# Layer-norm centring and the second bf16 residual subtraction moved from VectorE to GpSimd in the two-layer GNN kernel

A Trainium2 kernel in raw Bass, reviewed for correctness before it was run.

## The reference

~~~python
import numpy as np
import jax
import jax.numpy as jnp
def _softmax(x, axis=-1):
    return jax.nn.softmax(x, axis=axis)
def _gelu(x):
    return jax.nn.gelu(x, approximate=True)
def _silu(x):
    return jax.nn.silu(x)
def _sigmoid(x):
    return jax.nn.sigmoid(x)
def _layernorm(x, axis=-1, eps=1e-05):
    m = jnp.mean(x, axis=axis, keepdims=True)
    v = jnp.var(x, axis=axis, keepdims=True)
    return (x - m) / jnp.sqrt(v + eps)
def _scatter_add(tgt, idx, src, axis=0):
    return tgt.at[idx].add(src)
def _segment_sum(src, seg, n):
    return jax.ops.segment_sum(src, seg, n)
kernel_name = 'mk_gnn_preln_d2_gnn_r8_7b52c6'
def setup_inputs(seed: int=0):
    np.random.seed(seed)
    _w = jnp.asarray
    def _rec_inputs():
        import jax
        import jax.numpy as jnp
        _gk = jax.random.key(seed)
        x = -0.000202 + 1 * jax.random.normal(jax.random.fold_in(_gk, 1), (6250, 128), jnp.float32)
        src = jax.random.randint(jax.random.fold_in(_gk, 2), (100000,), 0, 6250, jnp.int32)
        dst = jnp.minimum((6250 * jax.random.uniform(jax.random.fold_in(_gk, 3), (100000,)) ** 2.0).astype(jnp.int32), 49999)
        _o = jnp.argsort(dst, stable=True)
        src = src[_o]
        dst = dst[_o]
        edge_attr_128 = -4.21973e-05 + 0.999841 * jax.random.normal(jax.random.fold_in(_gk, 11), (100000, 128), jnp.float32)
        return (x, src, dst, edge_attr_128)
    x, src, dst, edge_attr_128 = _rec_inputs()
    def _L0_gnn_setup():
        import jax, jax.numpy as jnp
        import numpy as np
        N = 6250
        E = 100000
        F_IN = 128
        H = 128
        def _sage_conv(x, src, dst, W_nbr, W_root, b):
            msgs = x[src]
            summed = jax.ops.segment_sum(msgs, dst, num_segments=N)
            deg = jax.ops.segment_sum(jnp.ones((src.shape[0], 1), x.dtype), dst, num_segments=N)
            agg = summed / jnp.maximum(deg, 1.0)
            return agg @ W_nbr + x @ W_root + b
        key = jax.random.key(seed)
        ks = jax.random.split(key, 8)
        s = 1.0 / np.sqrt(F_IN)
        sh = 1.0 / np.sqrt(H)
        return {'x': jax.random.normal(ks[0], (N, F_IN), dtype=jnp.float32), 'edge_index': jax.random.randint(ks[1], (2, E), 0, N, dtype=jnp.int64), 'W1_nbr': jax.random.normal(ks[2], (F_IN, H), dtype=jnp.float32) * s, 'W1_root': jax.random.normal(ks[3], (F_IN, H), dtype=jnp.float32) * s, 'b1': jnp.zeros((H,), dtype=jnp.float32), 'W2_nbr': jax.random.normal(ks[4], (H, H), dtype=jnp.float32) * sh, 'W2_root': jax.random.normal(ks[5], (H, H), dtype=jnp.float32) * sh, 'b2': jnp.zeros((H,), dtype=jnp.float32)}
    _L0_gnn_all = _L0_gnn_setup()
    _L0_gnn_in = {k: v for k, v in _L0_gnn_all.items() if k in ('W1_nbr', 'W1_root', 'b1', 'W2_nbr', 'W2_root', 'b2')}
    del _L0_gnn_all
    def _L1_gnn_setup():
        import jax, jax.numpy as jnp
        import numpy as np
        BN_EPS = 1e-05
        key = jax.random.key(seed)
        k1, k2, k3, k4 = jax.random.split(key, 4)
        N, E, H, ED = (12500, 75000, 128, 128)
        node_feats = jax.random.normal(k1, (N, H), dtype=jnp.float32)
        edge_feats = jax.random.normal(k2, (E, ED), dtype=jnp.float32)
        W = jax.random.normal(k3, (2 * H, 2 * H + ED), dtype=jnp.float32) * 0.05
        b = jnp.zeros((2 * H,), dtype=jnp.float32)
        gamma = jnp.ones((2 * H,), dtype=jnp.float32)
        beta = jnp.zeros((2 * H,), dtype=jnp.float32)
        edge_index = jax.random.randint(k4, (2, E), 0, N, dtype=jnp.int64)
        return {'node_feats': node_feats, 'edge_feats': edge_feats, 'W': W, 'b': b, 'gamma': gamma, 'beta': beta, 'edge_index': edge_index}
    _L1_gnn_all = _L1_gnn_setup()
    _L1_gnn_in = {k: v for k, v in _L1_gnn_all.items() if k in ('W', 'b', 'gamma', 'beta')}
    del _L1_gnn_all
    return {'x': x, 'src': src, 'dst': dst, 'edge_attr_128': edge_attr_128, 'L0_gnn_W1_nbr': _L0_gnn_in['W1_nbr'], 'L0_gnn_W1_root': _L0_gnn_in['W1_root'], 'L0_gnn_b1': _L0_gnn_in['b1'], 'L0_gnn_W2_nbr': _L0_gnn_in['W2_nbr'], 'L0_gnn_W2_root': _L0_gnn_in['W2_root'], 'L0_gnn_b2': _L0_gnn_in['b2'], 'L1_gnn_W': _L1_gnn_in['W'], 'L1_gnn_b': _L1_gnn_in['b'], 'L1_gnn_gamma': _L1_gnn_in['gamma'], 'L1_gnn_beta': _L1_gnn_in['beta']}
def reference(x, src, dst, edge_attr_128, L0_gnn_W1_nbr, L0_gnn_W1_root, L0_gnn_b1, L0_gnn_W2_nbr, L0_gnn_W2_root, L0_gnn_b2, L1_gnn_W, L1_gnn_b, L1_gnn_gamma, L1_gnn_beta):
    import jax
    import jax.numpy as jnp
    def _L0_gnn_ref(x, edge_index, W1_nbr, W1_root, b1, W2_nbr, W2_root, b2):
        import jax, jax.numpy as jnp
        import numpy as np
        N = 6250
        E = 100000
        F_IN = 128
        H = 128
        def _sage_conv(x, src, dst, W_nbr, W_root, b):
            msgs = x[src]
            summed = jax.ops.segment_sum(msgs, dst, num_segments=N)
            deg = jax.ops.segment_sum(jnp.ones((src.shape[0], 1), x.dtype), dst, num_segments=N)
            agg = summed / jnp.maximum(deg, 1.0)
            return agg @ W_nbr + x @ W_root + b
        src, dst = (edge_index[0], edge_index[1])
        h = jax.nn.relu(_sage_conv(x, src, dst, W1_nbr, W1_root, b1))
        out = _sage_conv(h, src, dst, W2_nbr, W2_root, b2)
        return out
    def _L1_gnn_ref(node_feats, edge_feats, W, b, gamma, beta, edge_index):
        import jax, jax.numpy as jnp
        import numpy as np
        BN_EPS = 1e-05
        H = node_feats.shape[1]
        src = edge_index[0]
        dst = edge_index[1]
        z = jnp.concatenate([node_feats[src], node_feats[dst], edge_feats], axis=1)
        z = z @ W.T + b
        mean = jnp.mean(z, axis=0)
        var = jnp.mean(jnp.square(z - mean), axis=0)
        z = (z - mean) * jax.lax.rsqrt(var + BN_EPS) * gamma + beta
        msg = jax.nn.sigmoid(z[:, :H]) * jax.nn.softplus(z[:, H:])
        agg = jnp.zeros_like(node_feats).at[src].add(msg)
        return node_feats + agg
    edge_index = jnp.stack([src, dst])
    h = jnp.maximum(_layernorm(x, axis=-1), 0.0)
    x = x + _L0_gnn_ref(h, edge_index, L0_gnn_W1_nbr, L0_gnn_W1_root, L0_gnn_b1, L0_gnn_W2_nbr, L0_gnn_W2_root, L0_gnn_b2)
    h = jnp.maximum(_layernorm(x, axis=-1), 0.0)
    x = x + _L1_gnn_ref(h, edge_attr_128, L1_gnn_W, L1_gnn_b, L1_gnn_gamma, L1_gnn_beta, edge_index)
    return x
_drawn_inputs = setup_inputs
def setup_inputs(seed=0):
    import zlib
    import numpy as np
    out = dict(_drawn_inputs(seed))
    spreads = {'L0_gnn_b1': (0.0, 0.316),
     'L0_gnn_b2': (0.0, 0.305),
     'L1_gnn_b': (0.0, 0.8),
     'L1_gnn_gamma': (1.0, 0.2),
     'L1_gnn_beta': (0.0, 0.1)}
    factors = {}
    for name, (base, spread) in spreads.items():
        noise = np.random.default_rng([zlib.crc32(name.encode()), seed]).standard_normal(out[name].shape)
        drawn = base * np.exp(spread * noise) if base else spread * noise
        out[name] = jnp.asarray(drawn.astype(out[name].dtype))
    for name, factor in factors.items():
        out[name] = (out[name] * factor).astype(out[name].dtype)
    return out
~~~

## The kernel before

This version passed the check below.

Parts that the change does not touch are left out, as marked.

~~~python
import concourse.bass as bass
from concourse import mybir
from contextlib import ExitStack
def build_gnn(nc, x, src_cols, dst_cols, src_rows, dst_rows, edge_t, w1n, w1r, w2n, w2r, b1, b2,
              wab, wc, lb, gamma_beta, out, edges):
    F32, BF16, I32, I16 = mybir.dt.float32, mybir.dt.bfloat16, mybir.dt.int32, mybir.dt.int16
    ALU = mybir.AluOpType
    ACT = mybir.ActivationFunctionType
    AX = mybir.AxisListType
    ds = bass.ds
    P = 128
    NP, F = x.shape
    NT = NP // P
    NB = 7
    NI = NT // NB
    GT = 4
    GE = GT * P
    NG = edge_t.shape[0]
    TILES = NG * GT
    E = edges
    SL = 4
    ITER = NG // SL
    ACC_OF = [n % 5 for n in range(SL * GT - 1)] + [5]
    ACCS = max(ACC_OF) + 1
    H2 = 2 * F
    F3 = 3 * F
    EPS = 1e-5
    SUBS = [(0, 3), (3, 5), (5, 7)]
    CH = len(SUBS) * NI
    assert NI * NB == NT and ITER * SL == NG and NG % 4 == 0 and NT == ITER
    HALF = NG // 2
    ctx = ExitStack()
    with ctx:
        def sb(name, shape, dt=F32):
            return ctx.enter_context(nc.sbuf_tensor(name, shape, dt))
        def dram(name, shape, dt=F32):
            return nc.dram_tensor(name, shape, dt).ap()
        def sem(name):
            return ctx.enter_context(nc.semaphore(name))
# ... lines 40 to 46 left out
        X = sb("X", [P, NT, F])
        H = sb("H", [P, NT, F])
        Q = sb("Q", [P, 3, NT, H2], BF16)
# ... lines 50 to 55 left out
        WAB = sb("WAB", [P, 2 * H2])
        WC = sb("WC", [P, H2])
        B1, B2 = sb("B1", [P, F]), sb("B2", [P, F])
        LB = sb("LB", [P, 2])
        GB = sb("GB", [P, 4])
# ... lines 61 to 74 left out
        ARENA = 11776
        arena = sb("arena", [P, ARENA])
        q_space = Q[:].rearrange("p a b c -> p (a b c)").bitcast(F32)
        def carve(space, at, *shape, dt=F32):
            n = 1
            for d in shape:
                n *= d
            w = n if dt in (F32, I32) else n // 2
            assert at + w <= space.shape[1], (at, w)
            v = space[:, at:at + w]
# ... lines 85 to 91 left out
        AGG, _ = carve(arena, 0, NT, F + 1)
# ... lines 93 to 108 left out
        gw_i, a = carve(q_space, a, 2, dt=I32)
        zero, a = carve(q_space, a, F)
        stat, a = carve(q_space, a, 6, NT)
        o_s, a = carve(q_space, a, 2, NB * F)
        rest, a = carve(q_space, a, 3, NB * F)
        parts, _ = carve(q_space, a, 5, NB * F3, dt=BF16)
        a = a + 3 * NB * F3 // 2
        rows, a = carve(q_space, a, SL * GT, F3, dt=BF16)
        onehot, a = carve(q_space, a, 2, GE, dt=BF16)
        s16, a = carve(q_space, a, 2, GE, dt=I16)
        junk, a = carve(q_space, a, 2, P)
        hs, a = carve(q_space, a, F)
        hst, a = carve(q_space, a, F)
        zin, a = carve(q_space, 0, SL, 2 * GE)
        soft, a = carve(q_space, a, SL, 2 * GE)
        s16b, a = carve(q_space, a, SL, GE, dt=I16)
        msg_t, a = carve(q_space, a, 2, GE)
        msg, a = carve(q_space, a, 2, GE)
        same, a = carve(q_space, a, 2, GE)
        drow, a = carve(q_space, a, SL, GE)
        fin, a = carve(q_space, 0, 3, ACCS * NB * F)
        PS = ctx.enter_context(nc.psum_tensor("PS", [P, 8, 512], F32))
        ps_agg = PS[:, 0, 0:F + 1]
        def banks(n):
            return PS[:, n:n + 2, :].rearrange("p a b -> p (a b)")[:, 0:NB * F]
        def bc(ap, n):
            return ap.unsqueeze(2).to_broadcast([ap.shape[0], ap.shape[1], n])
        def rep(ap, n):
            return ap.unsqueeze(1).to_broadcast([ap.shape[0], n, ap.shape[1]])
        class Sems:
            pass
        def ring(name, n):
            return [sem(f"{name}{k}") for k in range(n)]
        def split_sems(k, name):
            k.source = sem(f"{name}_source")
            k.part, k.rest = ring(f"{name}_part", 3), ring(f"{name}_rest", 2)
            k.stored = ring(f"{name}_stored", 5)
        def norm_sems(k, name):
            k.centred, k.squared = sem(f"{name}_centred"), sem(f"{name}_squared")
            k.squares_used = sem(f"{name}_squares_used")
            k.var, k.root = sem(f"{name}_var"), sem(f"{name}_root")
        in_idx, in_x, in_w = sem("in_idx"), ring("in_x", NI), sem("in_w")
        iota_done, consts = sem("iota_done"), sem("consts")
        natural_ready = sem("natural_ready")
        natural_stored, words_in = sem("natural_stored"), sem("words_in")
        zero_ready, acc_zeroed = sem("zero_ready"), sem("acc_zeroed")
        wait_done = sem("wait_done")
        floats_ready = sem("floats_ready")
        chain = sem("dve_chain")
        ln = Sems()
        split_sems(ln, "ln")
        norm_sems(ln, "ln")
        agg_zeroed = sem("agg_zeroed")
        idx_ready, rows_landed = ring("idx_ready", SL), ring("rows_landed", SL)
        conv, node = [], []
        for c in range(2):
            k = Sems()
            k.onehot_ready, k.sum_ready = sem(f"conv{c}_onehot_ready"), sem(f"conv{c}_sum_ready")
            k.sum_added, k.counted = sem(f"conv{c}_sum_added"), sem(f"conv{c}_counted")
            k.s16_landed = ring(f"conv{c}_s16_landed", 2)
            k.group_done, k.finished = sem(f"conv{c}_group_done"), sem(f"conv{c}_finished")
            conv.append(k)
            n = Sems()
            n.product = sem(f"node{c}_product")
            if c == 0:
                split_sems(n, "node0")
            else:
                norm_sems(n, "node1")
                n.x_ready, n.h_ready, n.stored = sem("node1_x_ready"), sem("node1_h_ready"), sem("node1_stored")
            n.root_staged, n.root_turned = sem(f"root{c}_staged"), sem(f"root{c}_turned")
            n.root_lhs, n.root_product, n.root_done = (
                sem(f"root{c}_lhs"), sem(f"root{c}_product"), sem(f"root{c}_done"))
            node.append(n)
        pq = Sems()
        pq.turned, pq.evicted, pq.product = sem("pq_turned"), sem("pq_evicted"), sem("pq_product")
        pq.p_ready, pq.p_stored = sem("pq_p_ready"), ring("pq_p_stored", 2)
        pq.part, pq.rest = ring("pq_part", 3), ring("pq_rest", 2)
        p1 = Sems()
        p1.oht_ready, p1.oht_used, p1.evicted = sem("pass1_oht_ready"), sem("pass1_oht_used"), sem("pass1_evicted")
# ... lines 188 to 231 left out
        def back(i, s, n):
            i, s = (i, s - n) if s >= n else (i - 1, s - n + SL)
            if isinstance(i, int) and not 0 <= i < ITER:
                return None
            return i, s
        def rows_of(tab, i):
# ... lines 238 to 242 left out
        def square(tab, g):
            return tab[ds(g, 1)].rearrange("a p e -> (a p) e")
        def node_tiles(t, i):
            return t[:, i * NB:(i + 1) * NB, :].rearrange("p a b -> p (a b)")
        def as_tiles(ap):
            return ap.rearrange("p (a b) -> p a b", b=F)
        def part(i, j):
            return parts[:, i % 5, :].rearrange("p (a b) -> p a b", b=F3)[:, :, j * F:(j + 1) * F]
        def pq_tiles(c):
# ... lines 252 to 266 left out
        def _(sp):
# ... lines 268 to 286 left out
            def store_parts(k, tab):
                for i in range(NI):
                    sp.wait_ge(k.part[2], i + 1)
                    sp.dma_start(rows_of(tab, i), parts[:, i % 5, :].rearrange("p (j f) -> p j f", f=F3)
                                 ).then_inc(k.stored[i % 5], 16)
            def load_src(c):
                with sp.Fori(0, ITER) as i:
# ... lines 294 to 297 left out
                    if c == 0:
                        zero_rows(i)
            store_parts(ln, h_tab[0])
            sp.wait_ge(zero_ready, 1)
            for k in range(ACCS):
                sp.dma_start(acc_tab[k][NP:NP + P, :], zero).then_inc(acc_zeroed, 16)
            load_src(0)
            store_parts(node[0], h_tab[1])
            load_src(1)
            for i in range(NI):
                sp.wait_ge(node[1].x_ready, i + 1)
                sp.dma_start(rows_of(acc_tab[0], i), X[:, i * NB:(i + 1) * NB, :]).then_inc(node[1].stored, 16)
            for i in range(NI + 1):
                if i < NI:
                    sp.wait_ge(node[1].h_ready, i + 1)
                    sp.dma_start(rows_of(acc_tab[1], i), H[:, i * NB:(i + 1) * NB, :]).then_inc(node[1].stored, 16)
                if i >= 1:
                    sp.wait_ge(pq.p_ready, len(SUBS) * i)
# ... lines 316 to 320 left out
            all_stored(sp, pq.p_stored)
            sp.wait_ge(pq.part[2], CH)
            sp.sem_inc(p1.z_free, 2)
            for s in range(SL):
                load_edges(s, s)
            def edges_in_z_out(i, s):
                g, q, n = i * SL + s, s % 2, i * 2 + s // 2
                if not (isinstance(i, int) and i == ITER - 1):
                    sp.wait_ge(p1.done, g + SL + 1)
                    load_edges(g + SL, s)
# ... lines 331 to 347 left out
                    g = i * SL + s
                    sp.wait_ge(p2.soft_ready, g + 1)
                    sp.wait_ge(p2.same_ready, g + 1)
                    sp.dma_start(zin[:, s, :], square(z_tab, g)).then_inc(p2.z_in[s], 16)
                    sp.dma_start(s16b[:, s, :], row16(src16_tab, g)).then_inc(p2.z_in[s], 16)
            def store_out(i):
                q = i % 3
                sp.wait_ge(fin_step, (ACCS - 1) * (i + 1))
                sp.dma_start(runs_of(out, i), fin[:, q, 0:NB * F]).then_inc(fin_out[q], 16)
            for k in range(ACCS):
                sp.wait_ge(p2.scattered[k], 16 * ITER * ACC_OF.count(k))
            for i in range(NI):
                q = i % 3
                if i >= 3:
                    sp.wait_ge(fin_out[q], 16 * (i // 3))
                for k in range(ACCS):
                    sp.dma_start(fin[:, q, k * NB * F:(k + 1) * NB * F], runs_of(acc_tab[k], i)).then_inc(fin_in[q], 16)
                if i >= 1:
                    store_out(i - 1)
            store_out(NI - 1)
            all_stored(sp, fin_out)
        @block.gpsimd
        def _(pool):
            nc.gpsimd.iota(iota_i[:], pattern=[[1, F]], base=0, channel_multiplier=0).then_inc(iota_done, 1)
            nc.gpsimd.iota(win_i[:, 0, :], pattern=[[-P, NT]], base=0, channel_multiplier=0).then_inc(iota_done, 1)
            nc.gpsimd.iota(win_i[:, 1, :], pattern=[[P, NT]], base=0, channel_multiplier=1).then_inc(iota_done, 1)
            nc.gpsimd.memset(zero, 0.0).then_inc(zero_ready, 1)
            nc.gpsimd.memset(ones[:], 1.0)
            nc.gpsimd.memset(ones_bf[:], 1.0)
            nc.gpsimd.memset(AGG, 0.0).then_inc(agg_zeroed, 1)
            def gather_all(n, table, buf, width):
                with pool.Fori(0, ITER) as i:
                    for s in range(SL):
                        pool.wait_ge(idx_ready[s], i + (n * ITER + 1))
                        pool.sem_inc(wait_done, 1)
                        for t in range(s * GT, s * GT + GT):
                            nc.gpsimd.indirect_dma_start(buf[:, t, 0:width], None, table,
                                                         bass.IndirectOffsetOnAxis(idx_slot[:, t:t + 1], 0)
                                                         ).then_inc(rows_landed[s], 16)
            all_stored(pool, ln.stored)
            gather_all(0, h_tab[0], rows, F3)
            pool.wait_ge(node[0].part[0], NI)
            nc.gpsimd.memset(AGG, 0.0).then_inc(agg_zeroed, 1)
            all_stored(pool, node[0].stored)
            gather_all(1, h_tab[1], rows, F3)
            all_stored(pool, pq.p_stored)
            gather_all(2, p_tab, prow, H2)
            def scatter(i, s):
                g = i * SL + s
                pool.wait_ge(p2.drow_ready, g + 3)
                if s == 1 and not isinstance(i, int):
                    pool.wait_ge(p2.scattered[ACCS - 1], i * 16)
                for k in range(GT):
                    n = s * GT + k
                    acc = ACC_OF[n]
                    before = ACC_OF[:n].count(acc)
                    if not isinstance(i, int) or before:
                        pool.wait_ge(p2.scattered[acc], (i * ACC_OF.count(acc) + before) * 16)
                    pool.sem_inc(p2.drow_free if k == GT - 1 else wait_done, 1)
                    nc.gpsimd.indirect_dma_start(acc_tab[acc], bass.IndirectOffsetOnAxis(idx_slot[:, n:n + 1], 0),
                                                 drow[:, s, k * F:(k + 1) * F], None,
                                                 compute_op=ALU.add).then_inc(p2.scattered[acc], 16)
            pool.wait_ge(node[1].stored, 16 * 2 * NI)
            pool.sem_inc(p2.drow_free, SL - 2)
            for s in range(SL):
                scatter(0, s)
            with pool.Fori(1, ITER) as i:
                for s in range(SL):
                    scatter(i, s)
        @block.scalar
        def _(act):
            act.wait_ge(in_idx, 64)
            nc.scalar.copy(dr16[0:HALF], dr_i[0:HALF]).then_inc(natural_ready, 1)
            nc.scalar.copy(sr16[0:HALF], sr_i[0:HALF]).then_inc(natural_ready, 1)
            nc.scalar.copy(src_f[:], src_i[:])
            nc.scalar.copy(dst_f[:], dst_i).then_inc(floats_ready, 1)
            def put_idx(table, g, s, signal):
                return nc.scalar.copy(idx_slot[:, s * GT:(s + 1) * GT], table[:, ds(g * GT, GT)]).then_inc(signal, 1)
            def squares(k):
                for i in range(NI):
                    act.wait_ge(k.centred, i + 1)
                    if i >= 2:
                        act.wait_ge(k.squares_used, i - 1)
                    nc.scalar.activation(o_s[:, i % 2, :], node_tiles(H, i), ACT.Square).then_inc(k.squared, 1)
                act.wait_ge(k.var, 1)
                nc.scalar.activation(stat[:, 3, :], stat[:, 2, :], ACT.Sqrt).then_inc(k.root, 1)
            def split(k, relu_of=None):
                for i in range(NI + 2):
                    if i < NI:
                        act.wait_ge(k.source, i + 1)
                        if i >= 5:
                            act.wait_ge(k.stored[i % 5], 16 * (i // 5))
                        out = part(i, 0)
                        if relu_of is None:
                            nc.scalar.copy(out, as_tiles(node_tiles(H, i))).then_inc(k.part[0], 1)
                        else:
                            nc.scalar.activation(node_tiles(H, i), relu_of[:, i % 2, :], ACT.Relu)
                            nc.scalar.activation(out, as_tiles(relu_of[:, i % 2, :]), ACT.Relu).then_inc(k.part[0], 1)
                    for j in (1, 2):
                        if 0 <= i - j < NI:
                            act.wait_ge(k.rest[j - 1], i - j + 1)
                            nc.scalar.copy(part(i - j, j), as_tiles(rest[:, (i - j) % 3, :])).then_inc(k.part[j], 1)
            squares(ln)
            split(ln)
            for c in range(2):
                k, n = conv[c], node[c]
                for s in range(SL):
                    put_idx(src_i, s, s, idx_ready[s])
                def conv_step(i, last=False):
                    for s in range(SL):
# ... lines 458 to 463 left out
                        act.wait_ge(k.group_done, i * SL + s + 1)
                        if not last:
                            put_idx(src_i, (i + 1) * SL + s, s, idx_ready[s])
                        if s == 1:
                            act.wait_ge(n.root_turned, i + 2)
                            nc.scalar.copy(hst, PS[:, 2, 0:F]).then_inc(n.root_lhs, 1)
                        elif s == 3:
                            act.wait_ge(n.root_product, i + 1)
                            act.sem_inc(wait_done, 1)
                            nc.scalar.copy((H if c == 0 else X)[:, ds(i, 1), :].rearrange("p a f -> p (a f)"),
                                           PS[:, 3, 0:F]).then_inc(n.root_done, 1)
                with act.Fori(0, ITER - 1) as i:
                    conv_step(i)
                conv_step(ITER - 1, last=True)
                if c == 0:
                    split(n, relu_of=o_s)
                else:
                    squares(n)
            def turned_h(i):
# ... lines 483 to 486 left out
            def second_part(c):
                act.wait_ge(pq.rest[0], c + 1)
                nc.scalar.copy(q_part(c, 1), q_rest(c)).then_inc(pq.part[1], 1)
            turned_h(0)
            for c in range(CH):
                i, (j0, j1) = c // len(SUBS), SUBS[c % len(SUBS)]
                act.wait_ge(pq.product, c + 1)
                if i >= 2 and j0 == 0:
                    act.wait_ge(pq.p_stored[i % 2], 16 * (i // 2))
                nc.scalar.copy(p_s[:, i % 2, j0 * H2:j1 * H2].rearrange("p (j f) -> p j f", f=H2), pq_bank(c, 0)
                               ).then_inc(pq.p_ready, 1)
                nc.scalar.copy(q_part(c, 0), pq_bank(c, 1)).then_inc(pq.part[0], 1)
                if j0 == 0 and i + 1 < NI:
                    turned_h(i + 1)
                if c >= 1:
# ... lines 502 to 510 left out
            all_stored(act, pq.p_stored)
            act.wait_ge(pq.part[2], CH)
            act.sem_inc(p1.evicted, 2)
            for s in range(SL):
# ... lines 515 to 528 left out
                act.wait_ge(p2.act_step, g + 1)
                nc.scalar.activation(soft[:, s, :], soft[:, s, :], ACT.Ln, bias=1.0).then_inc(p2.ln_ready, 1)
            def gate(i, s):
                g = i * SL + s
                act.wait_ge(p2.soft_ready, g + SL + 1)
                nc.scalar.activation(soft[:, s, 0:GE], soft[:, s, 0:GE], ACT.Exp, scale=-1.0
                                     ).then_inc(p2.gate_ready, 1)
            def take_msg(i, s):
                g, q = i * SL + s, s % 2
                act.wait_ge(p2.turned, g + 3)
                act.wait_ge(p2.merged, g + 1)
                nc.scalar.copy(msg[:, q, :], PS[:, 2 + q, :]).then_inc(p2.msg_ready, 1)
            def take_sums(i, s):
                g = i * SL + s
                act.wait_ge(p2.merged, g + 3)
                act.wait_ge(p2.drow_free, g + 1)
                nc.scalar.copy(drow[:, s, :], PS[:, 4 + s % 2, :])
                put_idx(scat_i, g, s, p2.drow_ready)
            def pass2(i, s):
                for n, stage in ((0, softened), (1, gate), (3, take_msg), (4, take_sums)):
                    at = back(i, s, n)
                    if at:
                        stage(*at)
            nc.scalar.preload_act_table_set("natural_log_exp_and_others")
            act.wait_ge(norm.ready, 1)
            act.sem_inc(p2.msg_ready, 2)
            act.sem_inc(p2.drow_ready, 2)
            in_turn(act, 4, pass2)
        @block.vector
        def _(dve):
            v = nc.vector
            step = stepper(dve, chain)
            dve.wait_ge(iota_done, 3)
            step(v.tensor_copy(iota[:], iota_i[:]))
            step(v.tensor_copy(wneg[:], win_i[:, 0, :]))
            step(v.tensor_copy(wpos[:], win_i[:, 1, :]))
            step(v.tensor_scalar(ident[:], iota[:], wpos[:, 0:1], None, ALU.is_equal))
            v.tensor_scalar(lower[:], iota[:], wpos[:, 0:1], None, ALU.is_lt).then_inc(consts, 1)
            def split(k, combine=None):
                for i in range(NI + 2):
                    if combine and i < NI:
                        combine(i)
                    for j in (0, 1):
                        n = i - j - (1 if combine else 0)
                        if not 0 <= n < NI:
                            continue
                        dve.wait_ge(k.part[j], n + 1)
                        if j == 0 and n >= 3:
                            dve.wait_ge(k.part[2], n - 2)
                        if j == 1:
                            dve.wait_ge(k.rest[0], n + 1)
                        v.tensor_tensor(as_tiles(rest[:, n % 3, :]),
                                        as_tiles(rest[:, n % 3, :] if j else node_tiles(H, n)), part(n, j),
                                        ALU.subtract).then_inc(k.rest[j], 1)
            def inverse_root(step, var, root, inv, tmp):
                step(v.reciprocal(inv, root))
                step(v.tensor_tensor(tmp, inv, inv, ALU.mult))
                step(v.tensor_tensor(tmp, tmp, var, ALU.mult))
                step(v.tensor_scalar(tmp, tmp, -0.5, 1.5, ALU.mult, ALU.add))
                step(v.tensor_tensor(inv, inv, tmp, ALU.mult))
            def row_sum(i):
                return v.tensor_reduce(stat[:, 0, i * NB:(i + 1) * NB], X[:, i * NB:(i + 1) * NB, :], AX.X, ALU.add)
            def layer_norm(k, out_ready):
                step(v.tensor_scalar(stat[:, 1, :], stat[:, 0, :], -1.0 / F, None, ALU.mult))
                for i in range(NI + 1):
                    if i < NI:
                        t = slice(i * NB, (i + 1) * NB)
                        v.tensor_tensor(H[:, t, :], X[:, t, :], bc(stat[:, 1, t], F), ALU.add).then_inc(k.centred, 1)
                    if i >= 1:
                        dve.wait_ge(k.squared, i)
                        v.tensor_reduce(stat[:, 0, (i - 1) * NB:i * NB], as_tiles(o_s[:, (i - 1) % 2, :]), AX.X, ALU.add
                                        ).then_inc(k.squares_used, 1)
                dve.wait_ge(k.squares_used, NI)
                v.tensor_scalar(stat[:, 2, :], stat[:, 0, :], 1.0 / F, EPS, ALU.mult, ALU.add).then_inc(k.var, 1)
                dve.wait_ge(k.root, 1)
                inverse_root(step, stat[:, 2, :], stat[:, 3, :], stat[:, 4, :], stat[:, 5, :])
                for i in range(NI):
                    t = slice(i * NB, (i + 1) * NB)
                    v.scalar_tensor_tensor(H[:, t, :], H[:, t, :], 0.0, bc(stat[:, 4, t], F), ALU.max, ALU.mult
                                           ).then_inc(out_ready, 1)
                    yield i
            for i in range(NI):
                dve.wait_ge(in_x[i], 16)
                step(row_sum(i))
            dve.wait_ge(in_idx, 64)
            d = dr_i[0:HALF]
            step(v.tensor_reduce(gmn_i[0:HALF], d, AX.X, ALU.min))
            step(v.tensor_reduce(gmx_i[0:HALF], d, AX.X, ALU.max))
            step(v.tensor_scalar(gmn_i[0:HALF], gmn_i[0:HALF], 7, None, ALU.logical_shift_right))
            step(v.tensor_scalar(gmx_i[0:HALF], gmx_i[0:HALF], 7, None, ALU.logical_shift_right))
            v.scalar_tensor_tensor(gw_i[0:HALF], gmn_i[0:HALF], 64.0, gmx_i[0:HALF], ALU.mult, ALU.add
                                   ).then_inc(natural_ready, 1)
            for i in layer_norm(ln, ln.source):
                pass
            split(ln)
            def add_sums(k, n, w):
                dve.wait_ge(k.sum_ready, n)
                dve.wait_ge(k.sum_added, n)
                a = AGG[:, ds(w, 1), :].rearrange("p a b -> p (a b)")
                v.tensor_tensor(a, a, ps_agg, ALU.add).then_inc(k.sum_added, 1)
            def sum_by_window(k, g, pair, before):
                lo, hi = windows(dve, g)
                with dve.Fori(lo, hi) as w:
                    n, w = tick(dve, pair), window(w)
                    v.scalar_tensor_tensor(onehot[:, ds(n % 2, 1), :].rearrange("p a (t b) -> p (a t) b", b=P),
                                           bc(dst_f[:, ds(g * GT, GT)], P), wneg[:, ds(w, 1)],
                                           rep(iota[:], GT), ALU.add, ALU.is_equal).then_inc(k.onehot_ready, 1)
                    add_sums(k, n, dve.snap(before, min_val=0, max_val=NT - 1))
                    dve.reg_mov(before, w)
            def count_repeats(k, g, j, i):
                dve.wait_ge(k.s16_landed[j], i * 16 + 16)
                for t in range(GT):
                    dve.wait_ge(k.counted, i * (2 * GT) + j * GT + t + 2 * GT - 1)
                    v.scalar_tensor_tensor(junk[:, t % 2, :], s16[:, j, t * P:(t + 1) * P],
                                           src_f[:, ds(g * GT + t, 1)], lower[:], ALU.is_equal, ALU.mult,
                                           accum_out=cnt[:, ds(g * GT + t, 1)]).then_inc(k.counted, 1)
            dve.wait_ge(natural_stored, 48)
            dve.wait_ge(words_in, 16)
            dve.wait_ge(floats_ready, 1)
            for c in range(2):
                k, n = conv[c], node[c]
                dve.wait_ge(agg_zeroed, c + 1)
                dve.sem_inc(k.sum_added, 1)
# ... lines 652 to 663 left out
                if c == 1:
                    dve.wait_ge(k.counted, (NG // 2 + 2) * GT)
                    big, _ = carve(q_space, 0, TILES)
                    step(v.tensor_scalar(bn[:, 0:1], wpos[:, 0:1], float(NP), None, ALU.add))
                    step(v.tensor_scalar(big, src_f[:], -1.0, bn[:, 0:1], ALU.mult, ALU.add))
                    step(v.tensor_scalar(cnt[:], cnt[:], 0.0, None, ALU.is_gt))
                    step(v.tensor_tensor(big, big, cnt[:], ALU.mult))
                    step(v.tensor_tensor(scat_i[:], big, src_f[:], ALU.add))
                dve.wait_ge(n.root_done, NT)
                if c == 0:
                    deg = AGG[:, :, F:F + 1].rearrange("p a b -> p (a b)")
                    step(v.tensor_scalar(stat[:, 0, :], deg, 1.0, None, ALU.max))
                    step(v.reciprocal(inv_deg[:], stat[:, 0, :]))
                def combine(i):
                    t = slice(i * NB, (i + 1) * NB)
                    dve.wait_ge(n.product, i + 1)
                    if c == 0 and i >= 2:
                        dve.wait_ge(n.part[0], i - 1)
                    o = as_tiles(o_s[:, i % 2, :])
                    step(v.tensor_tensor(o, as_tiles(banks(4 + i % 2 * 2)), bc(inv_deg[:, t], F), ALU.mult))
                    if c == 0:
                        v.tensor_tensor(o, o, H[:, t, :], ALU.add).then_inc(n.source, 1)
                    else:
                        v.tensor_tensor(X[:, t, :], o, X[:, t, :], ALU.add).then_inc(n.x_ready, 1)
                        dve.wait_ge(n.x_ready, i + 1)
                        step(row_sum(i))
                if c == 0:
                    split(n, combine)
            for i in range(NI):
                combine(i)
            def rests(c):
                if c < CH:
                    dve.wait_ge(pq.part[0], c + 1)
                    if c >= 2:
                        dve.wait_ge(pq.part[2], c - 1)
                    v.tensor_tensor(q_rest(c), pq_bank(c, 1), q_part(c, 0), ALU.subtract).then_inc(pq.rest[0], 1)
                if c >= 1:
                    dve.wait_ge(pq.part[1], c)
                    dve.wait_ge(pq.rest[0], c)
                    v.tensor_tensor(q_rest(c - 1), q_rest(c - 1), q_part(c - 1, 1), ALU.subtract
                                    ).then_inc(pq.rest[1], 1)
                    dve.wait_ge(pq.rest[1], c)
                    v.tensor_copy(q_part(c - 1, 2), q_rest(c - 1)).then_inc(pq.part[2], 1)
            for i in layer_norm(node[1], node[1].h_ready):
                if i >= 2:
                    for c in range(len(SUBS)):
# ... lines 710 to 712 left out
            def onehot_by_window(i, s, pair):
                lo, hi = windows(dve, i * SL + s)
                dve.wait_ge(p1.edges_landed[s], i * 32 + 32)
                with dve.Fori(lo, hi) as w:
                    m, w = tick(dve, pair), window(w)
                    dve.wait_ge(p1.oht_used, m)
                    v.tensor_scalar(oht[:, ds(m % 2, 1), :].rearrange("p a e -> p (a e)"), d16[:, s, :], wpos[:, ds(w, 1)], None, ALU.is_equal
                                    ).then_inc(p1.oht_ready, 1)
            def finish_z(g, q, valid=GE):
# ... lines 722 to 724 left out
                v.tensor_tensor(zb[:, q, :], zt[:, q, :], PS[:, 4 + 2 * q:6 + 2 * q, :].rearrange("p a b -> p (a b)"),
                                ALU.add).then_inc(p1.z_ready, 1)
                dve.wait_ge(p1.z_ready, g + 3)
                for h in range(2):
                    ins = v.bn_stats(stats[:, h, ds(g, 1), :].rearrange("p a b -> p (a b)"),
                                     zb[:, q, h * GE:h * GE + valid])
                ins.then_inc(p1.stats_done, 1)
            dve.wait_ge(pq.part[2], CH)
            all_stored(dve, pq.p_stored)
            dve.sem_inc(p1.z_ready, 2)
# ... lines 735 to 737 left out
            def pass1(i, s):
# ... lines 739 to 741 left out
                if at:
                    g = at[0] * SL + at[1]
                    finish_z(g, at[1] % 2, E - g * GE if isinstance(g, int) and g == NG - 1 else GE)
            in_turn(dve, 1, pass1)
            dve.wait_ge(p1.stats_done, NG + 2)
# ... lines 747 to 749 left out
            mv = bn[:, 0:4].rearrange("p (h k) -> p k h", k=2)
            v.tensor_scalar(bn[:, 4:6], mv[:, 1, :], EPS, None, ALU.add).then_inc(norm.var, 1)
            dve.wait_ge(norm.root, 1)
            inverse_root(nst, bn[:, 4:6], bn[:, 6:8], bn[:, 14:16], bn[:, 16:18])
            nst(v.tensor_tensor(bn[:, 8:10], bn[:, 14:16], GB[:, 0:2], ALU.mult))
            nst(v.tensor_tensor(bn[:, 18:20], mv[:, 0, :], bn[:, 8:10], ALU.mult))
            nst(v.tensor_tensor(bn[:, 10:12], GB[:, 2:4], bn[:, 18:20], ALU.subtract))
            nst(v.tensor_scalar(bn[:, 12:13], bn[:, 8:9], -1.0, None, ALU.mult))
            v.tensor_scalar(bn[:, 13:14], bn[:, 10:11], -1.0, None, ALU.mult).then_inc(norm.ready, 1)
            def take_z(i, s):
                g = i * SL + s
                dve.wait_ge(p2.z_in[s], i * 32 + 32)
                v.tensor_scalar(zin[:, s, 0:GE], zin[:, s, 0:GE], bn[:, 12:13], bn[:, 13:14], ALU.mult, ALU.add
                                ).then_inc(p2.dve_step, 1)
                v.tensor_scalar(zin[:, s, GE:2 * GE], zin[:, s, GE:2 * GE], bn[:, 9:10], bn[:, 11:12],
                                ALU.mult, ALU.add).then_inc(p2.dve_step, 1)
                dve.wait_ge(p2.dve_step, g * 2 + 2)
                v.tensor_scalar(soft[:, s, :].bitcast(I32), zin[:, s, :].bitcast(I32), 0x7FFFFFFF, None,
                                ALU.bitwise_and).then_inc(p2.abs_ready, 1)
            def soften(i, s):
# ... lines 770 to 773 left out
            def message(i, s):
                g, q = i * SL + s, s % 2
                dve.wait_ge(p2.merged, g + 1)
                v.tensor_tensor(same[:, q, :].rearrange("p (a b) -> p a b", b=P),
                                s16b[:, s, :].rearrange("p (a b) -> p a b", b=P),
                                bc(src_f[:, ds(g * GT, GT)], P), ALU.is_equal).then_inc(p2.same_ready, 1)
                dve.wait_ge(p2.gate_ready, g + 1)
                dve.wait_ge(p2.turned, g + 1)
# ... lines 782 to 801 left out
        def _(pe):
# ... lines 803 to 809 left out
            for c in range(2):
# ... lines 811 to 848 left out
                for i in range(NI):
                    if i >= 2:
                        pe.wait_ge(node[0].source if c == 0 else node[1].x_ready, i - 1)
                    for j in range(NB):
                        ins = mm(place(4 + i % 2 * 2, j), AGG[:, i * NB + j, 0:F], wn[:], start=True, stop=True)
                    ins.then_inc(n.product, 1)
            def turn_h(i):
                pe.wait_ge(node[1].h_ready, i + 1)
                if i >= 1:
                    pe.wait_ge(pq.evicted, i)
# ... lines 859 to 862 left out
            for c in range(CH):
# ... lines 864 to 867 left out
                if c >= 2:
                    pe.wait_ge(pq.rest[0], c - 1)
                for j in range(j0, j1):
                    bank = PS[:, 2 + 3 * (c % 2) + j - j0, :]
                    ins = mm(bank, ht[:, i % 2, j * F:(j + 1) * F], WAB[:], start=True, stop=True)
                ins.then_inc(pq.product, 1)
            pe.wait_ge(pq.part[2], CH)
            pe.sem_inc(p1.done, SL)
            pe.sem_inc(p1.oht_used, 2)
# ... lines 877 to 929 left out
def kernel(x, src, dst, edge_attr_128, L0_gnn_W1_nbr, L0_gnn_W1_root, L0_gnn_b1, L0_gnn_W2_nbr,
# ... lines 931 to 935 left out
    P, GE = 128, 512
    N, F = x.shape
    E = src.shape[0]
    NP = -(-N // P) * P
    NG = -(-E // GE)
    EP = NG * GE
# ... lines 942 to 961 left out
    args = {n: nc.dram_tensor(f"in_{n}", a.shape, mybir.dt.from_np(a.dtype), kind="ExternalInput").ap()
            for n, a in arrays.items()}
    out = nc.dram_tensor("out", (NP, F), mybir.dt.float32, kind="ExternalOutput").ap()
# ... lines 965 to 968 left out
~~~

## The change

The node-feature stages load VectorE heavily while GpSimd sits idle between its gather loops. The change gives GpSimd two elementwise jobs. `centre` subtracts the row mean from X into H for both layer norms, and `last_rests` forms the second residual of the three-way bf16 split. A new `mean` semaphore hands the row means to GpSimd, and the existing `centred` and `rest[1]` semaphores carry the results on to ScalarE. VectorE keeps the reductions, the variance and the first residual.

~~~diff
--- before.py
+++ after.py
@@ -144,8 +144,9 @@
             k.part, k.rest = ring(f"{name}_part", 3), ring(f"{name}_rest", 2)
             k.stored = ring(f"{name}_stored", 5)
         def norm_sems(k, name):
             k.centred, k.squared = sem(f"{name}_centred"), sem(f"{name}_squared")
+            k.mean = sem(f"{name}_mean")
             k.squares_used = sem(f"{name}_squares_used")
             k.var, k.root = sem(f"{name}_var"), sem(f"{name}_root")
         in_idx, in_x, in_w = sem("in_idx"), ring("in_x", NI), sem("in_w")
         iota_done, consts = sem("iota_done"), sem("consts")
@@ -383,14 +384,29 @@
                         for t in range(s * GT, s * GT + GT):
                             nc.gpsimd.indirect_dma_start(buf[:, t, 0:width], None, table,
                                                          bass.IndirectOffsetOnAxis(idx_slot[:, t:t + 1], 0)
                                                          ).then_inc(rows_landed[s], 16)
+            def centre(k):
+                pool.wait_ge(k.mean, 1)
+                for i in range(NI):
+                    t = slice(i * NB, (i + 1) * NB)
+                    nc.gpsimd.tensor_tensor(H[:, t, :], X[:, t, :], bc(stat[:, 1, t], F), ALU.add
+                                            ).then_inc(k.centred, 1)
+            def last_rests(k):
+                for i in range(NI):
+                    pool.wait_ge(k.part[1], i + 1)
+                    r = as_tiles(rest[:, i % 3, :])
+                    nc.gpsimd.tensor_tensor(r, r, part(i, 1), ALU.subtract).then_inc(k.rest[1], 1)
+            centre(ln)
+            last_rests(ln)
             all_stored(pool, ln.stored)
             gather_all(0, h_tab[0], rows, F3)
+            last_rests(node[0])
             pool.wait_ge(node[0].part[0], NI)
             nc.gpsimd.memset(AGG, 0.0).then_inc(agg_zeroed, 1)
             all_stored(pool, node[0].stored)
             gather_all(1, h_tab[1], rows, F3)
+            centre(node[1])
             all_stored(pool, pq.p_stored)
             gather_all(2, p_tab, prow, H2)
             def scatter(i, s):
                 g = i * SL + s
@@ -564,23 +580,18 @@
             step(v.tensor_copy(wpos[:], win_i[:, 1, :]))
             step(v.tensor_scalar(ident[:], iota[:], wpos[:, 0:1], None, ALU.is_equal))
             v.tensor_scalar(lower[:], iota[:], wpos[:, 0:1], None, ALU.is_lt).then_inc(consts, 1)
             def split(k, combine=None):
-                for i in range(NI + 2):
+                for i in range(NI + 1):
                     if combine and i < NI:
                         combine(i)
-                    for j in (0, 1):
-                        n = i - j - (1 if combine else 0)
-                        if not 0 <= n < NI:
-                            continue
-                        dve.wait_ge(k.part[j], n + 1)
-                        if j == 0 and n >= 3:
+                    n = i - (1 if combine else 0)
+                    if 0 <= n < NI:
+                        dve.wait_ge(k.part[0], n + 1)
+                        if n >= 3:
                             dve.wait_ge(k.part[2], n - 2)
-                        if j == 1:
-                            dve.wait_ge(k.rest[0], n + 1)
-                        v.tensor_tensor(as_tiles(rest[:, n % 3, :]),
-                                        as_tiles(rest[:, n % 3, :] if j else node_tiles(H, n)), part(n, j),
-                                        ALU.subtract).then_inc(k.rest[j], 1)
+                        v.tensor_tensor(as_tiles(rest[:, n % 3, :]), H[:, n * NB:(n + 1) * NB, :], part(n, 0),
+                                        ALU.subtract).then_inc(k.rest[0], 1)
             def inverse_root(step, var, root, inv, tmp):
                 step(v.reciprocal(inv, root))
                 step(v.tensor_tensor(tmp, inv, inv, ALU.mult))
                 step(v.tensor_tensor(tmp, tmp, var, ALU.mult))
@@ -588,17 +599,13 @@
                 step(v.tensor_tensor(inv, inv, tmp, ALU.mult))
             def row_sum(i):
                 return v.tensor_reduce(stat[:, 0, i * NB:(i + 1) * NB], X[:, i * NB:(i + 1) * NB, :], AX.X, ALU.add)
             def layer_norm(k, out_ready):
-                step(v.tensor_scalar(stat[:, 1, :], stat[:, 0, :], -1.0 / F, None, ALU.mult))
-                for i in range(NI + 1):
-                    if i < NI:
-                        t = slice(i * NB, (i + 1) * NB)
-                        v.tensor_tensor(H[:, t, :], X[:, t, :], bc(stat[:, 1, t], F), ALU.add).then_inc(k.centred, 1)
-                    if i >= 1:
-                        dve.wait_ge(k.squared, i)
-                        v.tensor_reduce(stat[:, 0, (i - 1) * NB:i * NB], as_tiles(o_s[:, (i - 1) % 2, :]), AX.X, ALU.add
-                                        ).then_inc(k.squares_used, 1)
+                v.tensor_scalar(stat[:, 1, :], stat[:, 0, :], -1.0 / F, None, ALU.mult).then_inc(k.mean, 1)
+                for i in range(NI):
+                    dve.wait_ge(k.squared, i + 1)
+                    v.tensor_reduce(stat[:, 0, i * NB:(i + 1) * NB], as_tiles(o_s[:, i % 2, :]), AX.X, ALU.add
+                                    ).then_inc(k.squares_used, 1)
                 dve.wait_ge(k.squares_used, NI)
                 v.tensor_scalar(stat[:, 2, :], stat[:, 0, :], 1.0 / F, EPS, ALU.mult, ALU.add).then_inc(k.var, 1)
                 dve.wait_ge(k.root, 1)
                 inverse_root(step, stat[:, 2, :], stat[:, 3, :], stat[:, 4, :], stat[:, 5, :])
~~~

## The check

The check is the build for the chip, then a run in the instruction-level simulator with its race detector on. The run must end, and the outputs must be finite and agree with the reference within bounds. The ways it can end:

A. it passes
B. a data race: two accesses to the same memory (SBUF, PSUM or DRAM) that nothing orders, a PSUM bank conflict among them
C. a semaphore race: a wait that different increments can meet, or an increment or clear that is not ordered with a wait and can change what the wait sees
D. deadlock or hang: instructions wait on each other for ever, whether the build finds the cycle, the simulator stops, or the run times out
E. NaN or inf turns up in an output or on the way
F. wrong values: finite, but they differ from the reference by more than the check allows
G. a read of memory that was never written or still holds another tile's data, or an access out of bounds
H. the build refuses the kernel: no space, an operand or instruction that the hardware rules do not allow, or a check of the builder such as low-precision accumulation
I. the chip stops the program with an error

## The review, before the run

Constants: NT = 49, NB = 7, NI = 7, NG = 196, ITER = 49. The code is hand-synchronised, so each moved instruction must regain the order that VectorE's program gave it.

**`centre`, inputs.** GpSimd waits only on `k.mean`. VectorE raises it once, after `wait_ge(in_x[i], 16)` and `step(row_sum(i))` for all seven blocks (ln), or after `wait_ge(n.x_ready, i + 1)` and the stepped row sums (node1). X and `stat[:, 1]` are therefore complete before GpSimd reads them.

**`centre`, output H.** ScalarE waits `centred >= i + 1` before Square. VectorE waits `squared >= 7` before the in-place `scalar_tensor_tensor` on H. The GpSimd write, the ScalarE read and the VectorE write form one chain. For node1, earlier H readers in conv 1 feed the root product, and VectorE waits `n.root_done, NT` before `mean`.

**`stat[:, 0]`.** The mean instruction reads it without a `step`, and `tensor_reduce` later overwrites it. That reduce waits on `squared`, which follows `centred`, which follows `mean`. Later Q writes over `stat` come from ScalarE after all seven `centred` waits.

**`o_s`.** Two slots. ScalarE waits `squares_used >= i - 1` for i >= 2, and VectorE now reduces in a plain loop up to `squares_used` = 7. For node1, the last combine reads of `o_s` are covered by the `x_ready` wait before `mean`.

**`last_rests`.** The old VectorE code waited on both `part[1]` and `rest[0]`; GpSimd waits on `part[1]` only. ScalarE waits `rest[0] >= n + 1` before it raises `part[1]`, so the dropped wait is implied. ScalarE's part 2 copy waits on `rest[1]`, which only GpSimd increments, seven times per split.

**`rest` slots (3).** VectorE writes block n >= 3 after `part[2] >= n - 2`, so block n-3 has passed GpSimd and ScalarE. Between the ln and node0 splits, ScalarE's order and the stored/gather chain separate the uses.

**`parts` overlap.** `a` advances by three slots for five, so slots 3 and 4 (2688 words) lie under `rows` (3072 words). GpSimd reads `part(i, 1)` before `all_stored` and the next gather, so no gather lands on a slot still being read. ScalarE's reuse after five blocks waits on `stored`, which follows `rest[1]` through `part[2]`.

**VectorE loop bounds.** `range(NI + 1)` covers n = 0..6 with the one-block combine offset and without it.

**Deadlock.** GpSimd's order is centre(ln), last_rests(ln), gather 0, last_rests(node0), AGG memset, gather 1, centre(node1), gather 2. Gather 0 needs ln stored, which needs `rest[1]`, already issued. By the time node0 needs `rest[1]`, conv 0 has consumed every gather. VectorE's wait at n = 3 needs `part[2]` = 1, reached at ScalarE's i = 2 from block 0's GpSimd result. Centre(node1) precedes the `p_stored` wait that depends on it.

**AGG.** The second memset still waits `node[0].part[0], NI`. VectorE enters conv 1 through `agg_zeroed`, which now also follows GpSimd's residual work.

**Hardware rules.** All GpSimd operands are in SBUF. The Trainium skill, "GPSIMD Engine Reference", warns that consecutive Pool instructions do not synchronise the eight cores; these operations are partition-local and read nothing the preceding Pool instruction wrote. The VectorE port contention that page describes costs time only. Zero-step broadcast and mixed fp32/bf16 inputs are the operands VectorE already took, but they are new on this engine. The change adds two more semaphores.

**Numerics.** The same fp32 add and subtract, on the same operands.

Least trusted place: `last_rests`, because its single wait relies on ScalarE's transitive order and it puts a mixed-dtype in-place `tensor_tensor` on GpSimd. The transitive order closes with real counts.

Chances: A 86%, B 4%, C 1%, D 3%, E 0.5%, F 1%, G 1%, H 3%, I 0.5%.

Forecast: A

## The result

The version passed the check.

## An earlier try

An earlier version of this change deadlocked:

~~~text
DeadlockException: Deadlock detected!
simulate(): machine quiescent with 22 timeline(s) still parked — deadlock:
  core 0 I-1161: parked on SemWait { wait: SyncWait { sync_type: semaphore, id: 159, ant_name: Some("node0_rest1"), wait_mode: sem_ge_imm, wait_value: Some(1), wait_reg: None }, receive_overhead_ns: 8 }
  core 0 I-1163: parked on DeviceAcquire { device: Engine { engine: Activation, component: WAIT_STAGE }, role: OTHER, parts: DeviceParts { mask: 65535, mode: 0 } }
  core 0 I-1164: parked on DeviceAcquire { device: Engine { engine: Activation, component: WAIT_STAGE }, role: OTHER, parts: DeviceParts { mask: 65535, mode: 0 } }
  core 0 I-1166: parked on DeviceAcquire { device: Engine { engine: Activation, component: WAIT_STAGE }, role: OTHER, parts: DeviceParts { mask: 65535, mode: 0 } }
  core 0 I-1168: parked on DeviceAcquire { device: Engine { engine: Activation, component: WAIT_STAGE }, role: OTHER, parts: DeviceParts { mask: 65535, mode: 0 } }
  core 0 I-1170: parked on DeviceAcquire { device: Engine { engine: Activation, component: WAIT_STAGE }, role: OTHER, parts: DeviceParts { mask: 65535, mode: 0 } }
[cut]
~~~

From that version to this one:

~~~diff
--- before.py
+++ after.py
@@ -394,21 +394,21 @@
             def last_rests(k):
                 for i in range(NI):
                     pool.wait_ge(k.part[1], i + 1)
                     r = as_tiles(rest[:, i % 3, :])
                     nc.gpsimd.tensor_tensor(r, r, part(i, 1), ALU.subtract).then_inc(k.rest[1], 1)
             centre(ln)
             last_rests(ln)
             all_stored(pool, ln.stored)
             gather_all(0, h_tab[0], rows, F3)
+            last_rests(node[0])
             pool.wait_ge(node[0].part[0], NI)
             nc.gpsimd.memset(AGG, 0.0).then_inc(agg_zeroed, 1)
-            last_rests(node[0])
             all_stored(pool, node[0].stored)
             gather_all(1, h_tab[1], rows, F3)
             centre(node[1])
             all_stored(pool, pq.p_stored)
             gather_all(2, p_tab, prow, H2)
             def scatter(i, s):
                 g = i * SL + s
                 pool.wait_ge(p2.drow_ready, g + 3)
                 if s == 1 and not isinstance(i, int):
~~~

## Which parts matter

Each of these was run through the same check:

- the change without its part at lines 568 to 582 (from `for i in range(NI + 2):`) of the kernel before: failed with a data race ("RaceCondition: Single-core race (core 0) / READ(Q) without proper synchronization with prior op WRITE(Q) which is Pool instruction #20, but this READ is only synchronized with Pool instructions through #19. / Prior Instruction I-542 :  PL TensorTensor wait:S[ln_part1]>=1 out=[dt.float32@Q_set+6076:[[18816, 128], [1, 896]]] in=[dt.float32@Q_set+6076:[[18816, 128], [1, 896]], dt.bfloat16@Q_set+17656:[[37632, 128], [384, 7], [1, 128]]] op=AluOpType.subtract  update:S[ln_rest1]++1")
- the change without its part at lines 592 to 600 (from `step(v.tensor_scalar(stat[:, 1, :], stat[:, 0, :], -1.0 / F, None, ALU`) of the kernel before: deadlocked ("DeadlockException: Deadlock detected! / simulate(): machine quiescent with 24 timeline(s) still parked — deadlock: /   core 0 I-1021: parked on SemWait { wait: SyncWait { sync_type: semaphore, id: 124, ant_name: Some("ln_rest1"), wait_mode: sem_ge_imm, wait_value: Some(1), wait_reg: None }, receive_overhead_ns: 8 }")

## Why

Three of the points below are decided by runs. The rest follows from the code, the pass and the race detector's silence.

**Place of `last_rests(node[0])`.** This is what the earlier try decides.

In the passing version GpSimd's order is:
- `gather_all(0, h_tab[0], rows, F3)`
- `last_rests(node[0])`
- `pool.wait_ge(node[0].part[0], NI)`

In the earlier try the wait for `part[0]` to reach 7 came first, then the AGG memset, then `last_rests(node[0])`.

On ScalarE, `split` raises `part[0]` once per trip, before the `for j in (1, 2)` loop of that trip:
- Trip i = 0 raises `part[0]` to 1.
- Trip i = 1 raises it to 2 and copies part 1 of block 0.
- Trip i = 2 raises it to 3, copies part 1 of block 1, then for j = 2 waits `k.rest[1]` for at least 1.
- Trips i = 3 to 6, which would bring `part[0]` to 7, come after that wait.

In the earlier try, then, ScalarE stood at `rest[1]` >= 1 with `part[0]` at 3. GpSimd, the only engine that raises `rest[1]`, stood earlier in its own code at `part[0]` >= 7. The tool names this wait: `node0_rest1`, `wait_value: Some(1)`.

The old kernel could keep the `part[0]` wait where it was, because VectorE raised `rest[1]`. Now block 0's residual is computed before GpSimd asks for all seven blocks.

**One owner for the second residual.** GpSimd does `r - part(i, 1)` in place. VectorE's `split` therefore had to lose its j = 1 half, since both engines would rewrite the same `rest` slot.

The run without that part failed with a data race. The prior operation was Pool's `TensorTensor` on Q, waiting on `ln_part1` and raising `ln_rest1`. The message does not name the reading engine.

GpSimd's single wait on `part[1]` is enough for its input. ScalarE waits `k.rest[0]` for the same block before it copies part 1. Within one split, a slot is reused only after VectorE's `dve.wait_ge(k.part[2], n - 2)`, which follows GpSimd through `rest[1]`.

**`mean` as the hand-over.** `centre` first does `pool.wait_ge(k.mean, 1)`, and the only increment is the new `.then_inc(k.mean, 1)` in `layer_norm`.

Without the `layer_norm` part nothing raises it. GpSimd stays in `centre(ln)`, which stands before `last_rests(ln)` in its code. VectorE still centres for itself, so ScalarE gets through `squares` and reaches `split`. It parks at `ln_rest1` >= 1, as the tool shows.

Before `mean`, VectorE has summed all of X. Afterwards `centred` and `squared` order GpSimd's write of H, ScalarE's read, and VectorE's in-place update of H.

**Place of the other new calls.** `last_rests(ln)` stands before `all_stored(pool, ln.stored)`, and `centre(node[1])` stands before `all_stored(pool, pq.p_stored)`. Each of those waits depends on the work just before it: `ln.stored` through ScalarE and SP, and `p_stored` through ScalarE, VectorE, PE and SP. Swapping either pair should close a cycle like the earlier one (not run).

**Not settled.** No run tests the reliance on `part[1]` alone, nor the overlap of `parts` slots 3 and 4 with `rows`, by breaking it. Neither deadlock report shows GpSimd's own parked wait, so its place is taken from the code. No timing is shown, so whether the move saves time is open.

## On a chip

No chip run is shown. By the Trainium skill's "GPSIMD Engine Reference", consecutive Pool instructions do not synchronise the eight cores. The moved operations are partition-local by the code, so that rule should not bite, but their speed on GpSimd and their port contention with VectorE remain unmeasured here.

## The review in hindsight

The forecast was right. The step that decided it was "VectorE's wait at n = 3 needs `part[2]` = 1, reached at ScalarE's i = 2 from block 0's GpSimd result". That follows ScalarE to the exact wait where the earlier try parked. The sentence before it, that conv 0 has by then consumed every gather, finds GpSimd free to serve it.

The remark that the dropped `rest[0]` wait is implied by `part[1]` was also correct by the code, and the pass agrees with it.

There is one real flaw. The review listed GpSimd's order, "last_rests(node0), AGG memset", and noted that the memset still waits for `node[0].part[0], NI`, without saying that this order carries the result. It put least trust in `last_rests` for its single wait and mixed dtypes. The earlier try shows that the position of the call was a fragile point. Counting `part[0]` as 3 at ScalarE's first `rest[1]` wait, against the 7 that GpSimd asks for, would have shown it from the code.

## What to carry to other kernels

When work moves to another engine in hand-synchronised code, check each wait that already stands ahead of it in that engine's program. If the wait asks for a count that the pipeline cannot reach without the moved work, the two engines block each other. Compare the count the pipeline has reached at its first dependence with the count being waited for. Take the work out of the old engine and add the hand-over signal in the same change: here one omission gave a data race and the other a deadlock.
